# A change to a kernel

A Trainium2 kernel in raw Bass. Each change is traced through the code before it is run; then its result is given, and at the end why.

## The inputs

From the reference program:

~~~python
kernel_name = 'mk_flamingo_gated_d2_seqx_r8_06e8e5'
~~~

The reference program's inputs, by name, type and shape:

~~~text
x: float32 [32, 128, 128]
ctx_1024: float32 [32, 128, 128]
g_xattn: float32 [2]
g_ffn: float32 [2]
L0_xattn_Wq: float32 [128, 128]
L0_xattn_bq: float32 [128]
L0_xattn_Wk: float32 [128, 128]
L0_xattn_bk: float32 [128]
L0_xattn_Wv: float32 [128, 128]
L0_xattn_bv: float32 [128]
L0_xattn_Wo: float32 [128, 128]
L0_xattn_bo: float32 [128]
L0_ffn_Wg: float32 [128, 8]
L0_ffn_W1: float32 [8, 128, 256]
L0_ffn_W2: float32 [8, 256, 128]
L1_xattn_Wq: float32 [128, 128]
L1_xattn_Wkv: float32 [128, 256]
L1_ffn_gate_w: float32 [8, 128]
L1_ffn_w1: float32 [8, 128, 512]
L1_ffn_b1: float32 [8, 512]
L1_ffn_w2: float32 [8, 512, 128]
L1_ffn_b2: float32 [8, 128]
~~~

## The kernel

This version passes the check below. Parts that the changes do not touch are left out, as marked.

~~~python
from contextlib import ExitStack
import numpy as np
import concourse.bass as bass
from concourse import mybir
F32 = mybir.dt.float32
F16 = mybir.dt.float16
BF16 = mybir.dt.bfloat16
I32 = mybir.dt.int32
ALU = mybir.AluOpType
ACT = mybir.ActivationFunctionType
AX_X = mybir.AxisListType.X
P = 128
B = 32
D = 128
H = 16
HD = D // H
G = 4
J = 4
E = 8
T = B * P
PAIRS = B // 2
CAP = T // E
HID = (256, 512)
TILE = 256
TILES = (T // TILE + E - 1, 2 * T // TILE + E - 1)
REG = T + TILE
ROW = D + 4
PAD_ROW = 2 * T
LN_EPS = 1e-5
SHIFT = 16384.0
SCALE = (HD ** -0.5, D ** -0.5)
W1COLS = (HID[0], HID[1] + HID[1] // P)
WCOLS = (W1COLS[0] + HID[0], W1COLS[1] + HID[1] + D)
# ... lines 34 to 41 stand in the diff
    one = np.ones((P, 1))
    parts = [
        ("ident", p == q),
        ("before", p < q),
        ("ones", np.ones((P, P))),
        ("segment", one * (np.arange(E * B)[None, :] % B != 0)),
        ("expert_less_e", one * (np.arange(E)[None, :] - E)),
        ("expert_region", one * (np.arange(E)[None, :] * REG)),
        ("tile_steps", one * (np.arange(2 * E)[None, :] * TILE)),
        ("tile_index", one * np.arange(max(TILES))[None, :]),
        ("segment8", one * (np.arange(E)[None, :] >= 0)),
        ("same_expert", p % E == q % E),
        ("segment_e", one * (np.arange(NB * E)[None, :] % E != 0)),
        ("region_share", one * (np.arange(E)[None, :] * (REG // P))),
        ("place", 2 * p + np.arange(2)[None, :]),
    ]
    at, cols = {}, []
    n = 0
    for name, a in parts:
        a = np.asarray(a, np.float32) * np.ones((P, 1), np.float32)
        at[name] = (n, n + a.shape[1])
        n += a.shape[1]
        cols.append(a)
    tokens = (np.arange(B)[None, :] * P + p).astype(np.int32)
    digits = np.arange(1, CANDS + 1)[None, :] << (BITS * np.arange(ROUNDS - 1, -1, -1)[:, None])
    rows = np.concatenate([tokens, tokens + T, np.broadcast_to(digits.reshape(1, -1), (P, ROUNDS * CANDS))],
                          axis=1).astype(np.int32)
# ... lines 69 to 74 left out
class Chain:
    def __init__(self, engine, sem):
        self.engine, self.sem, self.before, self.n = engine, sem, 0, 0
# ... lines 78 to 82 left out
    def link(self, instruction):
        instruction.then_inc(self.sem, 1)
        self.n += 1
        self.engine.wait_ge(self.sem, self.before + self.n)
class Pair:
    def __init__(self, layer, quarter, r):
        self.r, self.u = r, r % 2
        self.n = quarter + (PAIRS // 4) * layer
# ... lines 91 to 94 left out
class Group:
    def __init__(self, k):
        self.k, self.v = k, k % 2
        self.first, pairs = GROUPS[k]
        self.last = self.first + pairs - 1
        self.b, self.n = 2 * self.first, 2 * pairs
# ... lines 101 to 107 left out
def program(nc, at, x_in, ctx_in, gates_in, wsq_in, wg_in, vec_in, w0_in, w1_in, const_in,
# ... lines 109 to 112 left out
    with ExitStack() as ctx:
# ... lines 114 to 117 left out
        N = sb("N", [P, B, ROW])
# ... lines 119 to 159 left out
        SHX = sb("SHX", [P, NB * E + NB])
        EXG = sb("EXG", [P, NB * E + NB])
        TOP = sb("TOP", [P, NB])
        SUMS = sb("SUMS", [P, NB])
        DEN = sb("DEN", [P, NB])
        W2 = sb("W2", [P, NB])
        MINUS_ONE = sb("MINUS_ONE", [P, NB])
        M12 = sb("M12", [P, NB * E])
        CUM = sb("CUM", [P, NB * E])
        SH2 = sb("SH2", [P, NB * E])
        CHOICE = sb("CHOICE", [P, 2, NB * E])
        PLACED = sb("PLACED", [P, 2, NB * E])
        MASKG = sb("MASKG", [P, 2, 1 + NB, E], BF16)
# ... lines 173 to 190 left out
        SLOT = sb("SLOT", [P, 2, B], I32)
# ... lines 192 to 205 left out
        ST, MB, PF, PG, PA, PO = bank[0:2], bank[2:4], bank[4], bank[5], bank[6], bank[7]
        (loaded, x_loaded, experts_loaded, cx0, cx1, x_stats, x_rstd, x_norm, front_t, front_kept, qk_done, hi_done, hl_done, v_done,
         v_kept, written0, written1, spread0, spread1, m_banks, m_read, m_t, m_split, shift0, shift1, s_banks, exp_done,
         av_done, av_kept, o_t, o_kept, ok_t, ok_kept, wo_done, x_new, x_bias, bias_done, n_stats, n_rstd, n_copied, n_t,
         n_kept, lg_done, lg_kept, dve_own, pool_own, act_own, set_dve, set_pool, shifted, exp_e,
         mask_ready, counted, ranked, tables_ready, copied, scattered, pads, xg0, xg1, xg2, w_loaded, w_kept, meta,
         xg_t, xg_kept, h_done, gelu_done, y_done, y_kept, sc0, sc1, sc2, sc3, yl0, yl1, yl2, yl3, combined, stored,
         settled, g_shift, g_exp, g_mask, g_rank, g_read, g_sum, g_slot, g_weight) = (
            ctx.enter_context(nc.semaphore(n)) for n in """loaded x_loaded experts_loaded cx0 cx1 x_stats x_rstd x_norm front_t
            front_kept qk_done hi_done hl_done v_done v_kept written0 written1 spread0 spread1 m_banks m_read m_t m_split
            shift0 shift1 s_banks exp_done av_done av_kept o_t o_kept ok_t ok_kept wo_done x_new x_bias bias_done
            n_stats n_rstd n_copied n_t n_kept lg_done lg_kept dve_own pool_own act_own set_dve set_pool
            shifted exp_e mask_ready counted ranked tables_ready copied scattered pads xg0 xg1 xg2 w_loaded w_kept
            meta xg_t xg_kept h_done gelu_done y_done y_kept sc0 sc1 sc2 sc3 yl0 yl1 yl2 yl3 combined stored settled
            g_shift g_exp g_mask g_rank g_read g_sum g_slot g_weight""".split())
        WRITTEN, SPREAD = (written0, written1), (spread0, spread1)
        SHF, CXS, XGS = (shift0, shift1), (cx0, cx1), (xg0, xg1, xg2)
        SC = (sc0, sc1, sc2, sc3)
        YL = (yl0, yl1, yl2, yl3)
        def before(count):
            return max(count, 0) if isinstance(count, int) else count
        def settle(engine):
            engine.sem_inc(settled, 1)
        def const(name):
            a, b = at[name]
            return CONST[:, a:b]
        ident = const("ident")
# ... lines 233 to 239 stand in the diff
        def group(layer, last):
            for k in range(len(GROUPS)):
                if layer == 1 and Group(k).last == last:
                    return Group(k)
        def tile_slots(layer, slot):
            n = TILES[layer]
            for i in range(-2, n + 1):
                slot(lambda d: Tile(layer, i + d) if 0 <= i + d < n else None)
        def batch(pair, c):
            return X[:, (pair.b + c) * D:(pair.b + c + 1) * D]
        def two(pair):
            return X[:, pair.b * D:(pair.b + 2) * D].rearrange("p (c d) -> p c d", c=2)
        block = ctx.enter_context(nc.Block())
        @block.sync
        def _(sp):
            loads = [(CONST[:, :], const_in),
                     (X[:, 0:FIRST * D].rearrange("p (b d) -> p b d", b=FIRST), x_in[0:FIRST].rearrange("b p d -> p b d")),
                     (WSQ[:, :, :], wsq_in), (GATES[:, :], gates_in), (WG[:, :, :], wg_in), (VEC[:, :], vec_in)]
            assert len(loads) == LOADS
            for to, of in loads:
                sp.dma_start(to, of).then_inc(loaded, 16)
            def padding(p):
                if p in (0, 1):
                    sp.dma_start(xs[p][E * REG:, :], pads_in[E * TILE:, :]).then_inc(pads, 16)
            def matrices(p):
                if 2 <= p < 2 + E:
                    cols = slice((p - 2) * WCOLS[1], (p - 1) * WCOLS[1])
                    sp.dma_start(WALL[:, cols], w1_in[:, cols]).then_inc(w_loaded, 16)
            def attention_slot(p, pair):
                if a := pair(0):
                    sp.wait_ge(m_split, a.g + 1)
                    for part in range(2):
                        sp.dma_start(QS[96 + part:97 + part, a.r, :, :].rearrange("o h (c q) -> o (h c) q", c=2),
                                     MH[:, a.u, part, :]).then_inc(SHF[a.u], 16)
                if r := pair(2):
                    sp.wait_ge(WRITTEN[r.u], 80 * (r.h + 1))
                    sp.wait_ge(set_pool, 6)
                    sp.wait_ge(s_banks, before(8 * (r.g - 3)))
# ... lines 278 to 282 left out
                if n := pair(4):
# ... lines 284 to 286 left out
                if f := pair(3):
                    sp.wait_ge(SPREAD[f.u], 80 * f.h)
                    def write(s, part, cols):
                        sp.dma_start(spread[f.u, :, :, s, :, cols].rearrange("g j d n -> (g j) d n"),
                                     HL[:, f.u, part, cols]).then_inc(WRITTEN[f.u], 16)
# ... lines 292 to 299 left out
            def expert_layer(layer):
# ... lines 301 to 317 left out
                for k in range(4):
                    b = slice(8 * k, 8 * k + 8)
                    y = ys[layer].rearrange("(b p) d -> p b d", p=P)
                    if layer == 0:
                        sp.dma_start(Y0[:, b, :], y[:, b, :]).then_inc(YL[k], 16)
                    else:
                        sp.dma_start(N[:, b, 0:D], y[:, B + 8 * k:B + 8 * k + 8, :]).then_inc(YL[k], 16)
                        sp.dma_start(N2[:, b, 0:D], y[:, b, :]).then_inc(YL[k], 16)
            pair_slots(0, attention_slot, padding)
            expert_layer(0)
            pair_slots(1, attention_slot, matrices)
            expert_layer(1)
            for k in range(4):
                sp.wait_ge(combined, 4 + k + 1)
                sp.dma_start(out[8 * k:8 * k + 8].rearrange("b p d -> p b d"),
                             X[:, 8 * k * D:(8 * k + 8) * D].rearrange("p (b d) -> p b d", b=8)).then_inc(stored, 16)
            sp.wait_ge(stored, 64)
        @block.gpsimd
        def _(pool):
            chain = Chain(pool, pool_own)
            nc.gpsimd.memset(KS[96:98, :, :, :], SHIFT).then_inc(set_pool, 1)
            pool.wait_ge(set_pool, 1)
            nc.gpsimd.memset(EXPO[:, :], -0.5).then_inc(set_pool, 1)
            pool.wait_ge(set_pool, 2)
            chain.link(nc.gpsimd.memset(MINUS_ONE[:, :], -1.0))
            for r in range(4):
                nc.gpsimd.memset(QS_N2[0:96, 2 * r * H * P:2 * (r + 1) * H * P].bitcast(F32), 0.0).then_inc(set_pool, 1)
                pool.wait_ge(set_pool, r + 3)
# ... lines 346 to 352 stand in the diff
                        chain.link(nc.gpsimd.tensor_scalar(out=VE[:, n.u, :], in0=MV[:, n.u, :, 1], scalar1=LN_EPS, scalar2=None, op0=ALU.add))
                        nc.gpsimd.tensor_tensor(out=RSTD[:, n.u, :], in0=VE[:, n.u, :], in1=EXPO[:, :], op=ALU.pow).then_inc(x_rstd, 1)
                    if n and layer == 0:
                        if n.p == 0:
                            pool.wait_ge(bias_done, 2)
# ... lines 358 to 369 stand in the diff
                        nc.gpsimd.tensor_scalar(out=MINUS[:, z.u, :], in0=MV_N[:, z.u, :, 0], scalar1=-1.0, scalar2=None, op0=ALU.mult)
                        chain.link(nc.gpsimd.tensor_scalar(out=VE_N[:, z.u, :], in0=MV_N[:, z.u, :, 1], scalar1=LN_EPS, scalar2=None, op0=ALU.add))
# ... lines 372 to 377 stand in the diff
                                        N[:, b, :], None).then_inc(scattered, 16)
            def weights(d):
                n = d.n
                pool.wait_ge(g_sum, d.k + 1)
                second = EXG[:, n * E:n * E + n]
                chain.link(nc.gpsimd.tensor_scalar(out=DEN[:, 0:n], in0=SUMS[:, 0:n], scalar1=1e-9, scalar2=1.0, op0=ALU.mult, op1=ALU.add))
                chain.link(nc.gpsimd.tensor_tensor(out=DEN[:, 0:n], in0=DEN[:, 0:n], in1=second, op=ALU.add))
# ... lines 385 to 399 stand in the diff
                    for b in range(B):
                        dispatch(0, 0, b)
                for i in range(TILES[layer]):
                    a = Tile(layer, i)
                    pool.wait_ge(y_kept, a.g + 1)
                    for c in range(2):
                        pool.indirect_dma_start(ys[layer][:, :], bass.IndirectOffsetOnAxis(ap=META_ROW[:, a.f, c:c + 1], axis=0),
                                                YS[:, a.f, c, :], None).then_inc(SC[a.f], 16)
            for layer in range(2):
                pair_slots(layer, attention_slot(layer))
                expert_layer(layer)
        @block.scalar
        def _(act):
            chain = Chain(act, act_own)
            act.wait_ge(loaded, 16 * LOADS)
            act.dma_start(X[:, FIRST * D:].rearrange("p (b d) -> p b d", b=B - FIRST),
                          x_in[FIRST:].rearrange("b p d -> p b d")).then_inc(x_loaded, 16)
            act.dma_start(ROWS[:, :], rows_in).then_inc(experts_loaded, 16)
            act.dma_start(WALL[:, 0:E * WCOLS[0]], w0_in).then_inc(experts_loaded, 16)
            nc.scalar.activation(GATES[:, :], GATES[:, :], ACT.Tanh).then_inc(act_own, 1)
            chain.n = 1
            def attention_slot(layer):
                def slot(p, pair):
                    r, f, a, b, z, y = pair(2), pair(3), pair(0), pair(-1), pair(-2), pair(-3)
                    def exponentials(x, i):
                        if x:
                            c, g = i // G, i % G
                            act.wait_ge(s_banks, 8 * x.g + i + 1)
                            if g == 0:
                                act.wait_ge(av_done, before(2 * x.g + c - 1))
                            nc.scalar.activation(PT[:, c, 4 * g:4 * g + 4, :].rearrange("p j q -> p (j q)"),
# ... lines 431 to 440 stand in the diff
                    exponentials(b, 6)
                    if y:
                        act.wait_ge(n_rstd, y.g + 1)
                        for c in range(2):
                            last = nc.scalar.activation(N[:, y.b + c, 0:D], batch(y, c), ACT.Identity,
                                                        scale=RSTD_N[:, y.u, c:c + 1], bias=OFFSET_N[:, y.u, c:c + 1])
                        last.then_inc(n_copied, 1)
                    exponentials(b, 7)
                    if r:
                        act.wait_ge(v_done, r.g + 1)
                        act.wait_ge(av_done, before(2 * (r.g - 3)))
                        nc.scalar.activation(values_of(r), PF[:, 0:256].rearrange("p (k e d) -> p k e d", e=2, d=HD),
                                             ACT.Copy).then_inc(v_kept, 1)
                    exponentials(a, 0)
                    if f:
                        act.wait_ge(qk_done, f.g + 1)
                        act.wait_ge(WRITTEN[f.u], 80 * f.h)
                        if layer == 0:
                            for k in range(2):
                                last = nc.scalar.activation(HL[:, f.u, 0, 256 * k:256 * k + 256], PG[:, 256 * k:256 * k + 256],
                                                            ACT.Identity, bias=VEC[:, D + k:D + k + 1])
                        else:
                            last = nc.scalar.activation(HL[:, f.u, 0, :], PG[:, :], ACT.Copy)
                        last.then_inc(hi_done, 1)
                    if z and layer == 0:
                        act.wait_ge(ok_t, z.g + 1)
# ... lines 467 to 472 stand in the diff
                        nc.scalar.activation(NT[:, :], PF[:, 256:512], ACT.Copy).then_inc(n_kept, 1)
                    exponentials(a, 2)
                    if b:
                        act.wait_ge(av_done, 2 * b.g + 2)
                        act.wait_ge(o_t, b.g)
                        nc.scalar.activation(OT[:, :], PA[:, :], ACT.Copy).then_inc(av_kept, 1)
                    exponentials(a, 3)
                    if y:
                        act.wait_ge(lg_done, y.g + 1)
                        nc.scalar.activation(LG[:, y.b * E:(y.b + 2) * E], PF[:, 256:256 + 2 * E], ACT.Copy).then_inc(lg_kept, 1)
                return slot
            def values_of(a):
                blocks = VA[:, a.r, :, :, :].rearrange("p c h w -> p (c h w)").rearrange("p (k e w) -> p k e w", e=4, w=2 * HD)
                return blocks[:, :, 0:4:3, 0:HD]
            def expert_layer(layer):
                if layer == 0:
                    act.wait_ge(shifted, 1)
                    nc.scalar.activation(PR[:, :, :], PR[:, :, :], ACT.Exp).then_inc(exp_e, 1)
                def slot(tile):
                    if a := tile(1):
                        act.wait_ge(xg_t, a.g + 1)
                        act.wait_ge(h_done, before(Tile(layer, a.i - 2).hb + a.banks) if a.i >= 2 else a.hb - a.i * a.banks)
                        nc.scalar.activation(XGT[:, a.u, :], bank[4 + a.u][:, 0:TILE], ACT.Copy).then_inc(xg_kept, 1)
                    if a := tile(0):
                        act.wait_ge(y_done, before(a.g - 1))
                        if layer == 0:
                            act.wait_ge(h_done, a.hb + 1)
# ... lines 500 to 513 left out
        def _(pe):
# ... lines 515 to 520 left out
            def attention_slot(layer):
                WQ, WK, WV = (WSQ[:, 4 * layer + k, :] for k in range(3))
                def slot(p, pair):
                    f, r, m, a, b, z, y = pair(3), pair(2), pair(1), pair(0), pair(-1), pair(-2), pair(-3)
                    def scores(x, i):
                        if x:
# ... lines 527 to 530 left out
                            nc.tensor.matmul(ST[i % 2][:, :].rearrange("p (j q) -> p j q", j=J),
                                             KS[0:98, x.r, g, c * P:(c + 1) * P],
                                             QS[0:98, x.r, J * g:J * g + J, c * P:(c + 1) * P],
                                             start=True, stop=True).then_inc(s_banks, 1)
# ... lines 535 to 547 left out
                    if a:
                        pe.wait_ge(m_read, 8 * a.g + 8)
                        pe.wait_ge(hl_done, r.g + 1 if r else PAIRS * (layer + 1))
# ... lines 551 to 570 left out
                            pe.wait_ge(lg_kept, y.g)
                        for c in range(2):
                            last = nc.tensor.matmul(PF[:, c * P:(c + 1) * P], CT[:, r.r, c * P:(c + 1) * P],
                                                    WV, start=True, stop=True)
                        last.then_inc(v_done, 1)
                    scores_for_maxima(3)
                    scores(b, 7)
                    if f:
                        pe.wait_ge(CXS[f.u], 16 * (f.h + 1))
                        pe.wait_ge(hl_done, f.g)
                        if a:
                            pe.wait_ge(m_split, a.g + 1)
                        nc.tensor.matmul(PG[:, 256:512], WK, CT[:, f.r, :], start=True, stop=True)
                        pe.wait_ge(front_kept, f.g + 1)
                        nc.tensor.matmul(PG[:, 0:256], WQ, XT[:, f.u, :], start=True, stop=True).then_inc(qk_done, 1)
                    if z and layer == 0:
                        pe.wait_ge(o_kept, z.g + 1)
                        for c in range(2):
                            last = transpose(PO[:, c * P:(c + 1) * P], OK[:, c * D:(c + 1) * D])
                        last.then_inc(ok_t, 1)
                    scores_for_maxima(4)
                    if y:
                        pe.wait_ge(n_copied, y.g + 1)
                        if r:
                            pe.wait_ge(v_kept, r.g + 1)
                        pe.wait_ge(lg_kept, y.g)
                        for c in range(2):
# ... lines 598 to 611 stand in the diff
                            last = nc.tensor.matmul(PO[:, 256 + c * P:256 + (c + 1) * P], OKT[:, c * P:(c + 1) * P],
                                                    WSQ[:, 3, :], start=True, stop=True)
                        last.then_inc(wo_done, 1)
                    scores_for_maxima(6)
                    scores(a, 2)
                    if y:
                        pe.wait_ge(n_kept, y.g + 1)
                        for c in range(2):
                            last = nc.tensor.matmul(PF[:, 256 + E * c:256 + E * c + E], NT[:, c * P:(c + 1) * P],
                                                    WG[:, layer, :], start=True, stop=True)
                        last.then_inc(lg_done, 1)
                    scores_for_maxima(7)
                    scores(a, 3)
                    if b:
                        pe.wait_ge(av_kept, b.g + 1)
                        if layer == 1:
# ... lines 628 to 634 stand in the diff
                        last.then_inc(o_t, 1)
                def rank_group(d):
                    n = d.n
                    to = PO[:, 0:n * E].rearrange("p (b e) -> p b e", e=E)
                    mask = MASKG[:, d.v, :, :]
                    nc.tensor.matmul(to, BEFORE[:, :], mask[:, 1:n + 1, :], start=True, stop=False)
                    nc.tensor.matmul(to, ONES[:, :], SHARE[:, :].unsqueeze(1).broadcast_to([P, n, E]), start=False, stop=False)
                    for k in range(n):
                        last = nc.tensor.matmul(to[:, k:, :], ONES[:, :],
                                                mask[:, k:k + 1, :].broadcast_to([P, n - k, E]), start=False, stop=(k == n - 1))
                    last.then_inc(g_rank, 1)
                def values(b, c):
                    pe.wait_ge(exp_done, 8 * b.g + 4 * c + 4)
                    if c == 0:
                        pe.wait_ge(v_kept, b.g + 1)
                        pe.wait_ge(av_kept, b.g)
                    for j in range(J):
                        for g in range(G):
                            last = nc.tensor.matmul(PA[32 * g:32 * g + 32, 256 * c + P * (j // 2):256 * c + P * (j // 2) + P],
                                                    VA[:, b.r, c, head(g, j), :], PT[:, c, J * g + j, :],
                                                    start=(j % 2 == 0), stop=(j % 2 == 1))
                    last.then_inc(av_done, 1)
                return slot
            def rank():
                nc.tensor.matmul(PF[:, 0:E * B], BEFORE[:, :], MASK[:, :, :].rearrange("p e b -> p (e b)"), start=True, stop=True)
                nc.tensor.matmul(PG[:, 0:E * B], ONES[:, :], MASK[:, :, :].rearrange("p e b -> p (e b)"), start=True,
                                 stop=True).then_inc(ranked, 1)
            def expert_layer(layer):
# ... lines 663 to 677 left out
                else:
                    pe.wait_ge(g_mask, len(GROUPS) + 1)
                    nc.tensor.matmul(PG[:, 0:E], ONES[:, :], MASKG[:, len(GROUPS) % 2, 0, :], start=True, stop=True).then_inc(ranked, 1)
# ... lines 681 to 713 left out
        def _(dve):
            V = nc.vector
            chain = Chain(dve, dve_own)
            link = chain.link
# ... lines 718 to 722 left out
            V.tensor_copy(BEFORE[:, :], const("before")).then_inc(set_dve, 1)
# ... lines 724 to 727 left out
            V.memset(N[:, :, D:ROW], 0.0).then_inc(set_dve, 1)
# ... lines 729 to 731 left out
            link(V.tensor_tensor(out=VEC[:, 0:D], in0=PO[:, 0:D], in1=VEC[:, 0:D], op=ALU.add))
            V.tensor_scalar(out=BIAS[:, :], in0=VEC[:, 0:D], scalar1=GATES[:, 0:1], scalar2=None,
                            op0=ALU.mult).then_inc(bias_done, 1)
            def stats(pair, tmp, mv):
                V.bn_stats(out=tmp[:, 0, :], in_=batch(pair, 0))
                link(V.bn_stats(out=tmp[:, 1, :], in_=batch(pair, 1)))
                V.bn_aggr(out=mv[:, 0, :], in_=tmp[:, 0, :])
                return V.bn_aggr(out=mv[:, 1, :], in_=tmp[:, 1, :])
            def choose(d, step):
# ... lines 741 to 745 left out
                mark = chain.mark
                chain.sync()
                if step == 0:
                    dve.wait_ge(lg_kept, PAIRS + d.last + 1)
                    mark(V.tensor_reduce(out=TOP[:, 0:n], in_=lg, op=ALU.max, axis=AX_X))
                if step == 1:
                    dve.wait_ge(g_exp, d.k)
                    mark(V.tensor_tensor(out=three(SHX), in0=lg, in1=over(TOP[:, 0:n]), op=ALU.subtract))
                if step == 2:
                    mark(V.tensor_scalar(out=M12[:, 0:w], in0=SHX[:, 0:w], scalar1=0.0, scalar2=None, op0=ALU.is_ge))
                if step == 3:
                    mark(V.tensor_tensor_scan(out=CUM[:, 0:w], data0=const("segment_e")[:, 0:w], data1=M12[:, 0:w], initial=0.0,
                                              op0=ALU.mult, op1=ALU.add))
                if step == 4:
                    mark(V.scalar_tensor_tensor(out=CHOICE[:, 0, 0:w], in0=CUM[:, 0:w], scalar=1.0, in1=M12[:, 0:w],
                                                op0=ALU.is_equal, op1=ALU.mult))
                if step == 5:
                    mark(V.scalar_tensor_tensor(out=SH2[:, 0:w], in0=CHOICE[:, 0, 0:w], scalar=-3e38, in1=SHX[:, 0:w],
                                                op0=ALU.mult, op1=ALU.add))
                if step == 6:
                    V.tensor_reduce(out=SHX[:, w:w + n], in_=three(SH2), op=ALU.max, axis=AX_X).then_inc(g_shift, 1)
                if step == 7:
                    dve.wait_ge(g_shift, d.k + 1)
                    mark(V.tensor_tensor(out=three(M12), in0=three(SH2), in1=over(SHX[:, w:w + n]), op=ALU.is_ge))
                if step == 8:
                    mark(V.tensor_tensor_scan(out=CUM[:, 0:w], data0=const("segment_e")[:, 0:w], data1=M12[:, 0:w], initial=0.0,
                                              op0=ALU.mult, op1=ALU.add))
                if step == 9:
                    mark(V.scalar_tensor_tensor(out=CHOICE[:, 1, 0:w], in0=CUM[:, 0:w], scalar=1.0, in1=M12[:, 0:w],
                                                op0=ALU.is_equal, op1=ALU.mult))
                if step == 10:
                    V.tensor_tensor(out=MASKG[:, d.v, 1:n + 1, :], in0=three(CHOICE[:, 0]), in1=three(CHOICE[:, 1]),
                                    op=ALU.add).then_inc(g_mask, 1)
                if step == 11:
                    dve.wait_ge(g_mask, d.k + 1)
                    dve.wait_ge(g_rank, d.k)
                    total = V.tensor_reduce(out=MASKG[:, 1 - d.v, 0, :], in_=MASKG[:, d.v, 0:n + 1, :].rearrange("p b e -> p e b"),
                                            op=ALU.add, axis=AX_X)
                    if d.k < len(GROUPS) - 1:
                        mark(total)
                    else:
                        total.then_inc(g_mask, 1)
                if step == 12:
                    dve.wait_ge(g_exp, d.k + 1)
                    dve.wait_ge(g_weight, d.k)
                    V.tensor_reduce(out=SUMS[:, 0:n], in_=three(EXG), op=ALU.add, axis=AX_X).then_inc(g_sum, 1)
                if step == 13:
                    dve.wait_ge(g_rank, d.k + 1)
                    V.tensor_tensor(out=PLACED[:, :, 0:w], in0=CHOICE[:, :, 0:w], in1=PO[:, 0:w].unsqueeze(1).broadcast_to([P, 2, w]),
                                    op=ALU.mult).then_inc(g_read, 1)
                if step == 14:
# ... lines 797 to 810 stand in the diff
                            c, g = i // G, i % G
                            if i == 0:
                                dve.wait_ge(m_t, before(m.g - 1))
                            dve.wait_ge(m_banks, 8 * m.g + i + 1)
                            V.tensor_reduce(out=MX[:, m.u, 2 * J * g + c:2 * J * (g + 1):2],
                                            in_=MB[i % 2][:, :].rearrange("p (j k) -> p j k", j=J),
                                            op=ALU.max, axis=AX_X).then_inc(m_read, 1)
                    maxima(0)
                    if a:
                        dve.wait_ge(m_t, a.g + 1)
                        dve.wait_ge(SHF[a.u], 32 * a.h)
                        top = PG[0:32, 256:256 + P]
                        link(V.tensor_scalar(out=MH[:, a.u, 0, :], in0=top, scalar1=-1.0 / SHIFT, scalar2=None, op0=ALU.mult))
                        V.scalar_tensor_tensor(out=MH[:, a.u, 1, :], in0=top, scalar=-1.0 / SHIFT,
                                               in1=MH[:, a.u, 0, :], op0=ALU.mult, op1=ALU.subtract).then_inc(m_split, 1)
                    routing(0)
                    maxima(1)
                    if n:
                        dve.wait_ge(x_norm, before(n.g - 1))
                        dve.wait_ge(x_stats, n.g)
                        stats(n, STATS, MV[:, n.u]).then_inc(x_stats, 1)
                    routing(1)
                    maxima(2)
                    if z:
                        dve.wait_ge(o_t, z.g + 1)
                        dve.wait_ge(x_new, z.g)
                        if layer == 0:
                            dve.wait_ge(ok_t, z.g)
                        o = PO[:, :].rearrange("p (h w) -> p h w", w=2 * HD)
                        link(V.reciprocal(RC[:, :], o[:, :, HD]))
                        V.tensor_tensor(out=OK[:, :].rearrange("p (h d) -> p h d", d=HD), in0=o[:, :, 0:HD],
                                        in1=RC[:, :].unsqueeze(2).broadcast_to([P, 2 * H, HD]), op=ALU.mult).then_inc(o_kept, 1)
                    routing(2)
                    maxima(3)
                    if n:
                        dve.wait_ge(x_rstd, n.g + 1)
                        dve.wait_ge(front_t, before(n.g - 1))
                        for c in range(2):
                            last = V.tensor_scalar(out=XN[:, n.u, c * D:(c + 1) * D], in0=batch(n, c), scalar1=MV[:, n.u, c, 0:1],
                                                   scalar2=RSTD[:, n.u, c:c + 1], op0=ALU.subtract, op1=ALU.mult)
                        last.then_inc(x_norm, 1)
                    routing(3)
                    maxima(4)
                    routing(4)
                    maxima(5)
                    if f:
                        dve.wait_ge(hi_done, f.g + 1)
                        if layer == 0:
                            for k in range(2):
                                last = V.scalar_tensor_tensor(out=HL[:, f.u, 1, 256 * k:256 * k + 256], in0=PG[:, 256 * k:256 * k + 256],
                                                              scalar=VEC[:, D + k:D + k + 1],
                                                              in1=HL[:, f.u, 0, 256 * k:256 * k + 256], op0=ALU.add, op1=ALU.subtract)
                        else:
                            last = V.tensor_tensor(out=HL[:, f.u, 1, :], in0=PG[:, :], in1=HL[:, f.u, 0, :], op=ALU.subtract)
# ... lines 865 to 870 stand in the diff
                            dve.wait_ge(x_bias, z.p + 1)
                            V.scalar_tensor_tensor(out=two(z).rearrange("p c d -> p (c d)"), in0=PO[:, 256:512], scalar=GATES[:, 0:1],
                                                   in1=two(z).rearrange("p c d -> p (c d)"), op0=ALU.mult, op1=ALU.add).then_inc(x_new, 1)
                        else:
# ... lines 875 to 881 stand in the diff
                        dve.wait_ge(n_stats, z.g)
                        dve.wait_ge(n_copied, before(z.g - 1))
                        stats(z, STATS_N, MV_N[:, z.u]).then_inc(n_stats, 1)
                    routing(7)
                return slot
            def over_b(x):
                return x.unsqueeze(2).broadcast_to([P, E, B])
            def over_e(x):
                return x.unsqueeze(1).broadcast_to([P, E, B])
            def by_row(x):
                return x.rearrange("p e b -> p b e")
            def tt(out, a, b, op):
                link(V.tensor_tensor(out=out, in0=a, in1=b, op=op))
            def ts(out, a, s1, op0, s2=None, op1=None):
                link(V.tensor_scalar(out=out, in0=a, scalar1=s1, scalar2=s2, op0=op0, **({"op1": op1} if op1 else {})))
            def reduce(out, a, op):
                link(V.tensor_reduce(out=out, in_=a, op=op, axis=AX_X))
            pr = PR[:, :, :].rearrange("p b e -> p e b")
            ra, rb, rk, oh = RA[:, :, :], RB[:, :, :], RK[:, :, :], OH[:, :, :]
            sm = [SM[:, k, :] for k in range(8)]
            ex = [EX[:, k, :] for k in range(8)]
            less = over_b(const("expert_less_e"))
            def first_best(values, best, to):
                reduce(best, by_row(values), ALU.max)
                tt(rb, values, over_e(best), ALU.is_ge)
                tt(rb, rb, less, ALU.mult)
                reduce(sm[7], by_row(rb), ALU.min)
                tt(to, less, over_e(sm[7]), ALU.is_equal)
            def ranks(n):
                dve.wait_ge(ranked, n)
                link(V.tensor_tensor_scan(out=rk.rearrange("p e b -> p (e b)"), data0=const("segment"), data1=PG[:, 0:E * B],
                                          initial=0.0, op0=ALU.mult, op1=ALU.add))
                link(V.tensor_copy(ex[1], RK[:, :, B - 1]))
                tt(rk.rearrange("p e b -> p (e b)"), rk.rearrange("p e b -> p (e b)"), PG[:, 0:E * B], ALU.subtract)
                tt(rk.rearrange("p e b -> p (e b)"), rk.rearrange("p e b -> p (e b)"), PF[:, 0:E * B], ALU.add)
            def slot_of(choice, k):
                tt(rb, choice, rk, ALU.mult)
                reduce(sm[6], by_row(rb), ALU.add)
                link(V.tensor_copy(SLOT[:, k, :], sm[6]))
            def tables(layer):
                n = TILES[layer]
                link(V.tensor_copy(CNTI[:, :], ex[1]))
# ... lines 924 to 927 left out
                link(V.tensor_tensor_scan(out=ex[3], data0=const("segment8"), data1=ex[2], initial=0.0,
# ... lines 929 to 951 left out
                link(V.tensor_copy(TBL[:, 0, 0:n], tv[0]))
                link(V.tensor_copy(STARTF[:, 0:n], tv[0]))
# ... lines 954 to 960 left out
            def probabilities(layer):
                dve.wait_ge(lg_kept, PAIRS * (layer + 1))
# ... lines 963 to 968 left out
                link(V.reciprocal(sm[1], sm[0]))
                tt(PR[:, :, :], PR[:, :, :], sm[1].unsqueeze(2).broadcast_to([P, B, E]), ALU.mult)
            def fill(buffer, k, weight):
                link(V.tensor_copy(buffer[:, :, D], ROWS[:, k * B:(k + 1) * B]))
                link(V.tensor_copy(buffer[:, :, D + 1], weight))
            def route_by_experts():
# ... lines 975 to 977 left out
                link(V.tensor_copy(CAND[:, :], digit[:, 0, :]))
                link(V.memset(best, 0.0))
                dve.wait_ge(counted, 1)
                link(V.tensor_copy(PRT[:, :], PF[:, 0:B * E]))
                for t in range(ROUNDS):
# ... lines 983 to 987 left out
                    link(V.scalar_tensor_tensor(out=BEST[:, 0:CANDS], in0=PO[:, 0:CANDS], scalar=float(CAP),
# ... lines 989 to 996 left out
                link(V.tensor_copy(thr, PF[:, 0:E]))
                tt(ra, pr, over_b(thr), ALU.is_gt)
                tt(oh, pr, over_b(thr), ALU.is_equal)
                link(V.tensor_copy(MASK[:, :, :], oh))
# ... lines 1001 to 1017 left out
                fill(N, 0, sm[3])
            def expert_layer(layer):
                if layer == 0:
                    probabilities(layer)
                    dve.wait_ge(experts_loaded, 32)
                    dve.wait_ge(n_copied, PAIRS)
                    route_by_experts()
                    link(V.tensor_copy(ex[6], ex[1]))
                    V.tensor_copy(ex[7], ex[6]).then_inc(copied, 1)
                else:
                    dve.wait_ge(ranked, 3)
                    link(V.tensor_copy(ex[1], PG[:, 0:E]))
# ... lines 1030 to 1033 left out
                def slot(tile):
# ... lines 1035 to 1040 left out
                    if a := tile(1):
# ... lines 1042 to 1048 left out
                        else:
                            dve.wait_ge(meta, a.g)
                            is_first, is_second, w1, w2 = (PICK[:, k, :] for k in range(4))
                            link(V.scalar_tensor_tensor(out=is_first, in0=row[:, :, D + 3], scalar=STARTF[:, a.i:a.i + 1],
                                                        in1=const("place"), op0=ALU.subtract, op1=ALU.is_equal))
                            V.tensor_tensor(out=w1, in0=is_first, in1=row[:, :, D + 1], op=ALU.mult)
                            link(V.tensor_scalar(out=is_second, in0=is_first, scalar1=-1.0, scalar2=1.0, op0=ALU.mult, op1=ALU.add))
                            V.scalar_tensor_tensor(out=META_ROW[:, a.f, :], in0=is_second, scalar=float(T), in1=row[:, :, D],
                                                   op0=ALU.mult, op1=ALU.add)
                            link(V.tensor_tensor(out=w2, in0=is_second, in1=row[:, :, D + 2], op=ALU.mult))
                            V.tensor_tensor(out=META_W[:, a.f, :], in0=w1, in1=w2, op=ALU.add).then_inc(meta, 1)
                    if a := tile(-1):
# ... lines 1061 to 1063 left out
                        if layer == 1:
                            r = dve.value_load(TBL[0:1, 1, a.i:a.i + 1], min_val=0, max_val=(E - 1) * W)
                            link(V.tensor_tensor(out=YS[:, a.f, :, :], in0=y,
# ... lines 1067 to 1073 left out
            def combine(layer, k):
# ... lines 1075 to 1077 left out
                if layer == 1:
                    link(V.tensor_tensor(out=N2[:, rows, 0:D], in0=N2[:, rows, 0:D], in1=N[:, rows, 0:D], op=ALU.add))
# ... lines 1080 to 1131 left out
~~~

## The check

Each version is built for the chip and then run in the instruction-level simulator with its race detector on. The run must end, and the outputs must be finite and agree with the reference within bounds. A version can fail by a data race, a semaphore race, a deadlock, NaN or inf, wrong values, a read of memory that it has not written, or a refusal by the build. The simulator fills memory that was never written with NaN and refuses most reads of bytes that still belong to an earlier tile.

## Change 1, to the kernel above

~~~diff
--- before.py
+++ after.py
@@ -34,8 +34,8 @@
 BITS = 2
 CANDS = 2 ** BITS - 1
 ROUNDS = 30 // BITS
-GROUPS = ((0, 4), (4, 4), (8, 4), (12, 2), (14, 2))
-NB = 8
+GROUPS = ((0, 3), (3, 3), (6, 3), (9, 3), (12, 2), (14, 2))
+NB = 6
 def constants():
     p = np.arange(P)[:, None]
     q = np.arange(P)[None, :]
@@ -233,7 +233,7 @@
         LOADS = 6
         FIRST = B // 4
         def pair_slots(layer, slot, entering=None):
-            for p in range(-4, PAIRS + (3, 6)[layer]):
+            for p in range(-4, PAIRS + (3, 5)[layer]):
                 if entering:
                     entering(p)
                 slot(p, lambda d: Pair(layer, (p + d) // 4, (p + d) % 4) if 0 <= p + d < PAIRS else None)
@@ -346,7 +346,11 @@
             pool.wait_ge(loaded, 16 * LOADS)
             def attention_slot(layer):
                 def slot(p, pair):
-                    n, z = pair(4), pair(-2)
+                    n, a, z = pair(4), pair(0), pair(-2)
+                    todo = stores(p) if layer == 1 else []
+                    if layer == 1 and a:
+                        for k, b in todo[0:1]:
+                            dispatch(1, k, b)
                     if n:
                         pool.wait_ge(x_stats, n.g + 1)
                         pool.wait_ge(x_norm, before(n.g - 1))
@@ -358,12 +362,10 @@
                         pool.wait_ge(x_norm, n.g + 1)
                         nc.gpsimd.tensor_tensor(out=two(n), in0=two(n), in1=BIAS[:, :].unsqueeze(1).broadcast_to([P, 2, D]),
                                                 op=ALU.add).then_inc(x_bias, 1)
-                    for k in range(len(GROUPS)):
-                        d = Group(k)
-                        if layer == 1 and 6 <= p - d.last <= 9:
-                            placed(d, p)
-                    if d := group(layer, p - 5):
-                        weights(d)
+                    if layer == 1 and a:
+                        for unit, (k, b) in zip((3, 4, 5, 6), todo[1:]):
+                            pool.wait_ge(s_banks, 8 * a.g - 4 + unit + 1)
+                            dispatch(1, k, b)
                     if z:
                         pool.wait_ge(n_stats, z.g + 1)
                         pool.wait_ge(n_copied, before(z.g - 1))
@@ -372,6 +374,11 @@
                         chain.link(nc.gpsimd.tensor_tensor(out=RSTD_N[:, z.u, :], in0=VE_N[:, z.u, :], in1=EXPO[:, :], op=ALU.pow))
                         nc.gpsimd.tensor_tensor(out=OFFSET_N[:, z.u, :], in0=MINUS[:, z.u, :], in1=RSTD_N[:, z.u, :],
                                                 op=ALU.mult).then_inc(n_rstd, 1)
+                    if d := group(layer, p - 4):
+                        weights(d)
+                    if not a:
+                        for k, b in todo:
+                            dispatch(1, k, b)
                 return slot
             def dispatch(layer, k, b):
                 pool.indirect_dma_start(xs[layer][:, :], bass.IndirectOffsetOnAxis(ap=SLOT[:, k, b:b + 1], axis=0),
@@ -385,15 +392,19 @@
                 chain.link(nc.gpsimd.tensor_tensor(out=N[:, d.b:d.b + n, D + 1], in0=DEN[:, 0:n], in1=MINUS_ONE[:, 0:n], op=ALU.pow))
                 nc.gpsimd.tensor_tensor(out=N[:, d.b:d.b + n, D + 2], in0=N[:, d.b:d.b + n, D + 1], in1=second,
                                         op=ALU.mult).then_inc(g_weight, 1)
-            def placed(d, p):
-                turn = p - d.last - 6
-                if turn == 0:
-                    pool.wait_ge(g_slot, d.k + 1)
-                    pool.wait_ge(g_weight, d.k + 1)
-                    chain.link(nc.gpsimd.tensor_copy(N[:, d.b:d.b + d.n, D + 3], SLOT[:, 0, d.b:d.b + d.n]))
-                shares = (0, 5, 9, 13, 16) if d.n == 8 else (0, 8, 8, 8, 8)
-                for i in range(shares[turn], shares[turn + 1]):
-                    dispatch(1, i % 2, d.b + i // 2)
+                pool.wait_ge(g_slot, d.k + 1)
+                pool.wait_ge(g_weight, d.k + 1)
+                chain.link(nc.gpsimd.tensor_copy(N[:, d.b:d.b + n, D + 3], SLOT[:, 0, d.b:d.b + n]))
+            def stores(p):
+                todo = []
+                for k in range(len(GROUPS)):
+                    d = Group(k)
+                    turn = p - d.last - 5
+                    if turn in (0, 1, 2):
+                        count = 2 * d.n
+                        ends = (0, count // 3, 2 * count // 3, count) if d.n == 6 else (0, count, count, count)
+                        todo += [(i % 2, d.b + i // 2) for i in range(ends[turn], ends[turn + 1])]
+                return todo
             def expert_layer(layer):
                 if layer == 0:
                     pool.wait_ge(copied, 1)
@@ -431,10 +442,6 @@
                                                  ST[i % 2][:, :], ACT.Exp, scale=SCALE[layer]).then_inc(exp_done, 1)
                     exponentials(b, 4)
                     exponentials(b, 5)
-                    if d := group(layer, p - 5):
-                        act.wait_ge(g_shift, d.k + 1)
-                        act.wait_ge(g_weight, d.k)
-                        nc.scalar.activation(EXG[:, 0:d.n * (E + 1)], SHX[:, 0:d.n * (E + 1)], ACT.Exp).then_inc(g_exp, 1)
                     if f:
                         act.wait_ge(front_t, f.g + 1)
                         nc.scalar.activation(XT[:, f.u, :], PF[:, 0:256], ACT.Copy).then_inc(front_kept, 1)
@@ -467,6 +474,10 @@
                         act.wait_ge(wo_done, z.g)
                         nc.scalar.activation(OKT[:, :], PO[:, 0:256], ACT.Copy).then_inc(ok_kept, 1)
                     exponentials(a, 1)
+                    if d := group(layer, p - 4):
+                        act.wait_ge(g_shift, d.k + 1)
+                        act.wait_ge(g_weight, d.k)
+                        nc.scalar.activation(EXG[:, 0:d.n * (E + 1)], SHX[:, 0:d.n * (E + 1)], ACT.Exp).then_inc(g_exp, 1)
                     if y:
                         act.wait_ge(n_t, y.g + 1)
                         act.wait_ge(lg_done, y.g)
@@ -598,14 +609,14 @@
                             last = transpose(PF[:, 256 + c * P:256 + (c + 1) * P], N[:, y.b + c, 0:D])
                         last.then_inc(n_t, 1)
                     scores(a, 0)
-                    if d := group(layer, p - 5):
-                        pe.wait_ge(g_mask, d.k + 1)
-                        pe.wait_ge(o_kept, z.g + 1 if z else 2 * PAIRS)
-                        rank_group(d)
                     scores_for_maxima(5)
                     scores(a, 1)
                     if b:
                         values(b, 1)
+                    if d := group(layer, p - 4):
+                        pe.wait_ge(g_mask, d.k + 1)
+                        pe.wait_ge(o_kept, z.g + 1 if z else 2 * PAIRS)
+                        rank_group(d)
                     if z and layer == 0:
                         pe.wait_ge(ok_kept, z.g + 1)
                         for c in range(2):
@@ -628,7 +639,7 @@
                             pe.wait_ge(o_kept, b.g)
                         elif z:
                             pe.wait_ge(x_new, z.g + 1)
-                        if d := group(layer, p - 5):
+                        if d := group(layer, p - 4):
                             pe.wait_ge(g_read, d.k + 1)
                         for k in range(4):
                             last = transpose(PO[:, k * P:(k + 1) * P], OT[:, k * P:(k + 1) * P])
@@ -797,14 +808,13 @@
                     dve.wait_ge(g_read, d.k + 1)
                     V.tensor_reduce(out=SLOT[:, :, d.b:d.b + n], in_=PLACED[:, :, 0:w].rearrange("p k (b e) -> p k b e", e=E),
                                     op=ALU.add, axis=AX_X).then_inc(g_slot, 1)
-            STEPS = (((0,), (1,), (), (2,), (3, 4, 5), (), (6,), (7,)), ((8,), (9, 10), (11,), (), (12,), (), (13,), (14,)))
+            STEPS = ((0,), (1, 2), (3, 4), (5, 6), (7, 8, 9, 10), (11,), (13,), (14, 12))
             def attention_slot(layer):
                 def slot(p, pair):
                     def routing(u):
-                        for part in range(2):
-                            if d := group(layer, p - 4 - part):
-                                for step in STEPS[part][u]:
-                                    choose(d, step)
+                        if d := group(layer, p - 4):
+                            for step in STEPS[u]:
+                                choose(d, step)
                     m, a, b, z, f, n = pair(1), pair(0), pair(-1), pair(-2), pair(3), pair(4)
                     def maxima(i):
                         if m:
@@ -865,6 +875,7 @@
                         last.then_inc(hl_done, 1)
                     routing(5)
                     maxima(6)
+                    routing(6)
                     if z:
                         if layer == 0:
                             dve.wait_ge(wo_done, z.g + 1)
@@ -875,7 +886,6 @@
                             dve.wait_ge(o_kept, z.g + 1)
                             V.scalar_tensor_tensor(out=two(z).rearrange("p c d -> p (c d)"), in0=OK[:, :], scalar=GATES[:, 1:2],
                                                    in1=two(z).rearrange("p c d -> p (c d)"), op0=ALU.mult, op1=ALU.add).then_inc(x_new, 1)
-                    routing(6)
                     maxima(7)
                     if z:
                         dve.wait_ge(x_new, z.g + 1)
~~~

### Trace

1. The hunks, in order.
- GROUPS goes from five groups (4,4,4,2,2 pairs) to six (3,3,3,3,2,2). NB goes from 8 to 6, which sizes SHX, EXG, TOP, SUMS, DEN, M12, CUM, SH2, CHOICE, PLACED, MASKG and `segment_e`.
- Layer 1 slots end at p=20 instead of 21.
- Pool slot: `stores(p)` and `dispatch` calls, with new waits on `s_banks`. `placed` is gone. `weights` moves behind the z work and to p-4.
- `weights` gains the `g_slot` and `g_weight` waits and the copy to N column D+3.
- ACT: the group Exp (SHX to EXG) moves behind `exponentials(a, 1)`, at p-4.
- PE: `rank_group` (PO) moves behind `values(b, 1)`, at p-4. The `g_read` wait also moves to p-4.
- DVE: STEPS becomes one part of eight entries, and `routing(6)` moves ahead of the x_new block.

2. Sizes. The largest group has 3 pairs, so n=6, w=48. SHX holds 6*8+6=54 columns and Exp reads `d.n * (E + 1)`=54. MASKG has 1+6=7 rows and `mask[:, 1:n + 1, :]` ends at 7. `segment_e` has 48 columns, and a scan over 32 takes a prefix that still resets every 8. PO takes 48 fp32 columns, inside one bank. The groups cover pairs 0..15 without a gap. SBUF shrinks.

3. Slots. `last` is 2, 5, 8, 11, 13, 15, so routing falls at p = 6, 9, 12, 15, 17, 19. `range(-4, 21)` includes 19, and at most one group is found per slot.

4. Does every store go out once? For n=6 count is 12 and ends are (0,4,8,12): group 0 at p=7,8,9, group 1 at 10..12, group 2 at 13..15, group 3 at 16..18. Groups 4 and 5 send 8 each on turn 0, at p=18 and p=20. The last slot is 20, so group 5 is included. With a present (p up to 15) todo has 4 entries, one sent first and three zipped with units 3, 4, 5, so zip drops nothing. From p=16, `if not a` sends everything, 12 at p=18. The total is 4*12+2*8=64, which equals 2*B.

5. STEPS names 0..14 once each, with 12 after 14. Entries (1,2), (3,4), (5,6), (7..10) now run back to back. Each `choose` starts with `chain.sync()` and most steps end in `mark`; the bodies of both are left out. The unmarked steps have their own waits: step 6 increments `g_shift` and step 7 waits `d.k + 1`; step 10 increments `g_mask` and step 11 waits it; step 13 increments `g_read` and step 14 waits it. Step 12 reads only EXG, guarded by `g_exp`, so running after 14 costs it nothing.

6. Is MASKG parity still right with six groups? Group 5 has v=1, so its total goes to `MASKG[:, 0, 0, :]`. PE reads `MASKG[:, len(GROUPS) % 2, 0, :]`, index 0. The wait is `g_mask` >= 7: six increments from step 10 plus one from step 11 of k=5. Those agree. Step 11 of group k overwrites the total that rank k-1 reads, after `g_rank` >= k. Step 10 of group k overwrites rows that rank k-2 read, and step 11 of k-1 already waited `g_rank` >= k-1. Rank k reads the total written by step 11 of k-1, which was marked and synced before step 10 of k.

7. PO, now written later in the slot. At p=6 PE waits `o_kept` >= z.g+1 (pair 4), the DVE's last read of the previous transposes. Rank writes, DVE step 13 reads, and PE's transposes into PO wait `g_read` >= k+1. At p=17 and p=19 there is no b, so PE does not wait `g_read` itself. Could rank 5 at p=19 write PO under step 13 of group 4? Rank 5 waits `g_mask` >= 6, from step 10 of group 5. The DVE passed step 14 of group 4, which waited `g_read` >= 5, before that. The order holds, also bank-wise. At p=19 z is None and `2 * PAIRS`=32 is the full count of `o_kept`. ACT reads PO only for layer 0.

8. Could ACT, waiting `g_shift` behind `exponentials(a, 1)`, close a cycle? Step 6 is in routing(3). The DVE reaches it past maxima(3) and past x_norm, which needs Pool's `x_rstd`. PE issues scores_for_maxima(3) before scores(a,0), needing nothing from ACT's later part. Pool makes `x_rstd` before any `s_banks` wait. The DVE's `hi_done` wait is in the f block after maxima(5), and ACT's f block needs `front_t` and `qk_done`, which PE issues after scores(b,7). Step 6 therefore precedes that dependence. No cycle.

9. PE waits `g_mask` for step 10, in routing(4), behind maxima(4). Scores for maxima 4 and 5 are already issued. The DVE then waits `g_rank` >= k+1 at routing(6), behind maxima(6). Rank is before scores_for_maxima(6) on PE, which needs only earlier reads by maxima. The final transposes wait `g_read` from routing(6), and scores_for_maxima(7) comes before them. Step 12 needs ACT's Exp, which needs scores(a,1), issued before rank. This closes too.

10. Pool's new waits: `8 * a.g - 4 + unit + 1`. At p=7, a.g=23: thresholds 184, 185, 186, which are score 7 of pair 22 and scores 0 and 1 of pair 23. Only PE increments `s_banks`, in order. PE needs ACT's exponentials for these; ACT needs `n_rstd` of y, which Pool made one slot earlier. At p=9, 12, 15 stores and routing coincide. PE's path to scores(a,1) does not include rank any more, and ACT's group Exp needs `g_weight` >= k from the previous group, at least three slots back there. No cycle.

11. `weights` blocks Pool until step 12 at the end of the same slot p. Does the DVE need Pool after the z work in that slot? Its Pool waits are `x_rstd` (earlier in Pool's slot) and `g_weight` >= k (previous group). Pool's `n_stats` wait is met before routing(7). Step 14 comes before 12, so the `g_slot` wait is met as well.

12. EXG and SHX reuse. Step 1 waits `g_exp` >= k before overwriting SHX. Exp waits `g_weight` >= k before EXG, and Pool's last read of `second` carries that increment. SUMS is rewritten after `g_weight` >= k. CHOICE of group k is rewritten by group k+1 after step 14 waited `g_read`. PLACED is read by step 14 and rewritten by the next group's step 13, after that group's step 7 waited `g_shift`, which its step 6 increments behind that read.

13. Is N complete at dispatch? Columns D+1 and D+3 are linked, D+2 is waited through `g_weight` >= k+1, and the first dispatch of the group is one slot later. Columns 0:D come from ACT at slot last+3. For group 5 Pool's last `n_copied` wait (p=17, value 30) covers only pair 13. Pairs 14 and 15 are ordered another way: `g_sum` follows step 0, which waits `lg_kept` >= 32, and PE's logits came behind `n_copied`. SLOT is ordered by `g_slot`. The Trainium skill's GPSIMD page warns that Pool instructions are not ordered across Q7 cores; here each core reads its own partitions, and the DMA follows a linked wait.

14. Moving routing(6) ahead of x_new only delays x_new. In layer 0 `group` returns None, so nothing changes. In layer 1 x_new reads OK, not PO. The later `x_new` and `n_stats` waits are on the DVE's own earlier increments.

15. Operands: the copy to D+3 is the old Pool operation, SBUF int32 to fp32. No Pool operand touches PSUM. Lines left out (SHARE, Chain, the scattered total) see the same 64 stores and the same forms.

16. Nothing failing was found. The riskiest new access is rank 5's write to PO at p=19 without a direct `g_read` wait, closed by `pe.wait_ge(g_mask, d.k + 1)` behind step 14's `dve.wait_ge(g_read, d.k + 1)`. The forecast is a pass, with a small remainder for the hidden `mark` and `sync` bodies.

Verdict before the run: it passes the check (chance of passing: 88 in 100).

### Result

The version passed the check.

## Why change 1 passed

A near version deadlocked:

~~~text
DeadlockException: Deadlock detected!
simulate(): machine quiescent with 5 timeline(s) still parked — deadlock:
  Core 0: SP is stuck at I-1401 (EventSemaphore, just before kernel.py:313): scattered (Sem156) is 1280 and must be >= 1536. Everything found on this core that adds to it has run; PL I-2999 (DMACopy, kernel.py:384) is the last in program order.
  Core 0: PL is stuck at I-3014 (RegisterMove, just before kernel.py:416): y_kept (Sem169) is 23 and must be >= 24. DVE I-15173 (TensorScalarPtr, kernel.py:1079) would add 1, but comes 39 instructions after I-15089, where DVE is stuck; 38 more instructions would add to it.
[cut]
~~~

From that version to this one:

~~~diff
--- before.py
+++ after.py
@@ -397,4 +397,5 @@
                 chain.link(nc.gpsimd.tensor_copy(N[:, d.b:d.b + n, D + 3], SLOT[:, 0, d.b:d.b + n]))
             def stores(p):
+                todo = []
                 for k in range(len(GROUPS)):
                     d = Group(k)
@@ -403,6 +404,6 @@
                         count = 2 * d.n
                         ends = (0, count // 3, 2 * count // 3, count) if d.n == 6 else (0, count, count, count)
-                        return [(i % 2, d.b + i // 2) for i in range(ends[turn], ends[turn + 1])]
-                return []
+                        todo += [(i % 2, d.b + i // 2) for i in range(ends[turn], ends[turn + 1])]
+                return todo
             def expert_layer(layer):
                 if layer == 0:
~~~

The riskiest place is the list of layer 1 stores where two groups share a slot. Group 3 (`last` 11) has its turns at p = 16, 17 and 18. Group 4 (`last` 13) starts at p = 18, and its turn 2 falls on p = 20, where group 5 (`last` 15) starts. `todo += [...]` collects every matching group, so p = 18 gives 4 + 8 stores and p = 20 gives 0 + 8. Layer 1 issues 64.

The near version returned at the first match. At p = 18 it returned group 3's 4 stores and lost group 4's 8. At p = 20 it returned group 4's empty range `count` to `count` and lost group 5's 8. That leaves 48.

Each store adds 16 to `scattered`: 32 * 16 = 512 from layer 0 plus 48 * 16 = 768 gives the message's 1280, and 64 * 16 = 1024 gives the required 1536. SP waits for stores that no instruction issues. The DVE and Pool stops likely follow from that.

The deciding rule comes from the code and the message: a wait for a total (`must be >= 1536`) needs at least that much to be added by instructions that are issued. The group waits hold as well: `g_mask` in front of rank 5 lies behind step 14's `g_read` wait. Behaviour on a chip was not run.

The trace in hindsight. The forecast was right. Step 4 decided it: it listed turns by slot, found 12 stores at p = 18 and 8 at p = 20, and reached 4*12+2*8=64, the count the near version missed by 16.

Step 8 is false in "needs `front_t` and `qk_done`, which PE issues after scores(b,7)": only `qk_done` is incremented there. No printed line after `scores(b, 7)` increments `front_t`, and ACT waits for it before `exponentials(b, 6)`.

Step 5 rested on the left-out bodies of `mark` and `sync`, and step 10 on the left-out definition of `g`. The pass settles the doubt about `mark` and `sync` for the simulator only.

To carry over. When work is spread over slots and the groups are resized, tabulate which groups fall in each slot, an empty last turn included, and compare the total issued with the final semaphore wait. Check that a search through the groups does not stop at the first match where two of them overlap.
